# A change to a kernel

A Trainium2 kernel in raw Bass for eight cores. Each change is traced through the code before it is run; then its result is given, and at the end why.

## The inputs

From the reference program:

~~~python
kernel_name = 'mk_sandwich_d1_jaxref_1024_8476a2'
~~~

The reference program's inputs, by name, type and shape, before any split over the cores:

~~~text
L0_attn_x: float32 [2, 8192, 1024]
L0_attn_wq: float32 [1024, 1024]
L0_attn_wk: float32 [1024, 1024]
L0_attn_wv: float32 [1024, 1024]
L0_attn_wg: float32 [1024, 1024]
L0_attn_wo: float32 [1024, 1024]
L0_ffn_gate_w: float32 [16, 1024]
L0_ffn_gate_b: float32 [16]
L0_ffn_We1: float32 [16, 1024, 512]
L0_ffn_be1: float32 [16, 512]
L0_ffn_We2: float32 [16, 512, 1024]
L0_ffn_be2: float32 [16, 1024]
L0_ffn_We3: float32 [16, 1024, 512]
L0_ffn_be3: float32 [16, 512]
L0_ffn_ws1: float32 [1024, 1024]
L0_ffn_bs1: float32 [1024]
L0_ffn_ws2: float32 [1024, 1024]
L0_ffn_bs2: float32 [1024]
L0_ffn_ws3: float32 [1024, 1024]
L0_ffn_bs3: float32 [1024]
~~~

## The kernel

This version passes the check below. Parts that the changes do not touch are left out, as marked.

~~~python
from contextlib import ExitStack
import numpy as np
import ml_dtypes
import concourse.bass as bass
import concourse.mybir as mybir
from concourse.bass_utils import run_bass_kernel_spmd
F32 = mybir.dt.float32
BF16 = mybir.dt.bfloat16
I32 = mybir.dt.int32
AF = mybir.ActivationFunctionType
ALU = mybir.AluOpType
AX = mybir.AxisListType
NCORE = 8
B, S, D = 2, 8192, 1024
H, DH = 16, 64
E, INTER = 16, 512
WROW = 12 * D + 16
EPS = 1e-5
ROPE_BASE = 10000.0
SPLIT = ((2, 19), (19, 17), (36, 15), (51, 13))
ROWS = 64 * 128
NOX = max(no for _, no in SPLIT)
NTILEX, NLOADX = 2 * NOX + E - 1, NOX + E - 1
NCAST = 60
NX = 7
SBUF_BASE = 16512
SBUF_END = 229376
class Arena:
    def __init__(self, nc, base=SBUF_BASE):
        self.nc = nc
        self.off = base
    def alloc(self, name, shape, dtype, align=64):
        per_part = int(np.prod(shape[1:])) * mybir.dt.size(dtype)
        self.off = (self.off + align - 1) // align * align
        t = self.nc.alloc_sbuf_tensor_at(name, list(shape), dtype, offset=self.off)
        self.off += per_part
        assert self.off <= SBUF_END, f"SBUF overflow at {name}: {self.off}"
        return t
class Plan:
    def __init__(self, np_, no):
        self.NP, self.NO = np_, no
        self.GT = np_ + no
        self.NTILE, self.NLOAD = 2 * no + E - 1, no + E - 1
        self.NS1 = 8 * ((no + 3) // 4)
        self.NCB = (no + 7) // 8
    def first_tile(self, k):
        return 2 * k if k <= self.NO else k + self.NO
    def ntiles(self, k):
        return 2 if k < self.NO else 1
    def tile_of(self, k):
        return self.first_tile(k + 1) - 1
    def load_of(self, i):
        return (i // 2, i % 2) if i < 2 * self.NO else (i - self.NO, 0)
    def xf(self, g):
        return (g + self.NP % 2) // 2 % 2, (g + self.NP % 2) % 2
    def alone(self, t):
        return t == self.NO - 1 and t % 2 == 0
    def width(self, tb):
        return 128 * min(4, self.NO - 4 * tb)
    def casts(self, step):
        prefix = [3 if self.NP < 4 else int(g > 3 and g % 3 > 0) for g in range(self.NP)]
        rest = NCAST - sum(prefix) - (self.NO - 5)
        marks = [sum(prefix[:g]) for g in range(self.NP)]
        marks += [sum(prefix) + rest * t // self.NO for t in range(self.NO + 1)] + [NCAST]
        return range(marks[step], marks[step + 1])
    def k_half(self, g, hf):
        return 2 * g + hf if g < self.NP else 2 * self.NP + 4 * (g - self.NP) + 2 + hf
    def q_half(self, t, hf):
        return 2 * self.NP + 4 * t + hf
    def own_unit(self, t, i):
        if t >= self.NO:
            return 4 * self.NP + 8 + 10 * (self.NO - 1) + i - 8
        return 4 * self.NP + (8 + 10 * (t - 1) if t else 0) + i
    def emptied(self, u):
        if u < 4 * self.NP:
            g, j = u // 4, u % 4
            return ("rope_rdy", self.k_half(g, j) + 1) if j < 2 else ("v_ev", 2 * g + j - 1)
        o = u - 4 * self.NP
        t, i = (0, o) if o < 8 else ((o - 8) // 10 + 1, (o - 8) % 10)
        if t >= self.NO:
            t, i = self.NO, i + 8
# ... lines 82 to 91 left out
PLANS = [Plan(*counts) for counts in SPLIT]
def build_nc():
    nc = bass.Bass("TRN2", target_bir_lowering=False)
    def din(name, shape, dt=F32):
        return nc.dram_tensor(name, list(shape), dt, kind="ExternalInput").ap()
    place_in = din("place", [1, 1], I32)
    x_all = din("x_all", [ROWS, D])
    w_in = {n: din(n, [D, D]) for n in ("wq", "wk", "wv", "wg", "wo")}
    gate_wT = din("gate_wT", [D, E])
    wpk = din("wpk", [E * 128, 12 * D])
# ... lines 102 to 104 left out
    eb_in = din("eb", [E * 128, 8])
# ... lines 106 to 108 left out
    rcf_in = din("rcf", [128, 400])
    rcb_in = din("rcb", [128, 424], BF16)
    out_t = nc.dram_tensor("out", [NOX * 128, D], F32, kind="ExternalOutput").ap()
    xscr = nc.dram_tensor("xscr", [NOX * 128, D], F32, kind="Internal").ap()
    xrow = nc.dram_tensor("xrow", [NOX * 128, D], BF16, kind="Internal").ap()
    st = nc.dram_tensor("st", [E * 128, WROW], BF16, kind="Internal").ap()
    sst = nc.dram_tensor("sst", [3, D, D], BF16, kind="Internal").ap()
    ydr = nc.dram_tensor("ydr", [NOX * 256, D], F32, kind="Internal").ap()
    A = Arena(nc)
# ... lines 118 to 130 left out
    xt = A.alloc("xt", [128, NX, D], F32)
    a_sb = A.alloc("a_sb", [128, D], F32)
    xln = A.alloc("xln", [128, 2, D], BF16)
# ... lines 134 to 143 left out
    KB = 1024
    SLOT = 2 * WROW + 32
    HB = 64 * KB
    SB = HB + NOX * 2 * KB
# ... lines 148 to 150 left out
    rcb = A.alloc("rcb_sb", [128, 424], BF16)
    rcf = A.alloc("rcf_sb", [128, 400], F32)
# ... lines 153 to 159 left out
    xln2 = A.alloc("xln2", [128, D], BF16)
# ... lines 161 to 171 left out
    rn3 = A.alloc("rn3", [128, 3], F32, align=32)
    def over(name, shape, dtype, at):
        return nc.alloc_sbuf_tensor_at(name, list(shape), dtype, offset=attn_base + at)
# ... lines 175 to 224 left out
    PU = [nc.alloc_psum_tensor(f"PU{i}", [128, 512], F32) for i in range(3)]
    PS = [nc.alloc_psum_tensor(f"PS{i}", [128, 512], F32) for i in range(2)]
    PT = nc.alloc_psum_tensor("PT", [128, 8, 128], BF16)
    PC = nc.alloc_psum_tensor("PC", [128, 512], F32)
    PO = nc.alloc_psum_tensor("PO", [128, 512], F32)
# ... lines 230 to 232 left out
    SPAIR = [(PU[0], PU[1]), (PU[2], PS[0]), (PS[1], PT_f)]
    PY = [PS[0], PS[1], PO]
    ZPAIR = [(PU[0], PU[1]), (PU[2], PT_f), (PS[0], PS[1]), (PC, PO)]
    def PUa(u):
        return PU[u % 3].ap().rearrange("p (c n) -> p c n", n=128)
    def PUv(u):
        return PU[u % 3].ap().rearrange("p (c n) -> p c n", n=256)
    xa_t = x_all.rearrange("(t p) d -> p t d", p=128)
    xs_t = xscr.rearrange("(t p) d -> p t d", p=128)
    o_t = out_t.rearrange("(t p) d -> p t d", p=128)
    xr_t = xrow.rearrange("(t p) d -> p t d", p=128)
    y_t = ydr.rearrange("(t j p) d -> p t j d", j=2, p=128)
    names = (
        ["ld_place", "ld_const", "ld_rc", "ld_eb", "ld_gw", "cast_b2", "cast_s", "cast_e", "s0_rdy", "mhalf_rdy",
         "ld_wk", "ld_wv", "ld_wg", "ld_wq", "ld_wo",
         "ld_x0", "ld_x1", "ld_x2", "ld_x3", "ld_x4", "ld_x5", "ld_x6", "ld_kc0", "ld_kc1", "ld_kc2", "ld_kc3",
         "mv1", "ve1", "rs1", "nm1", "xln_rdy", "tx_mm", "tx_ev", "mv2", "ve2", "rs2", "nm2", "an_rdy",
         "x2_rdy", "mv3", "ve3", "rs3", "nm3", "xln2_rdy", "tx2_mm", "tx2_ev", "st_x",
         "k_mm", "q_mm", "q_sc", "v_mm", "g_mm", "w_mm", "rope_rdy", "rope_add", "v_ev", "g_ev", "w_ev",
         "xg0_rdy", "st_mm", "s_ev", "tq_mm", "tq_ev", "tk_mm", "tk_ev", "sc_mm", "mk_rdy", "av_mm", "m_rdy",
         "spill0", "spill1", "ld_s1", "ld_s3", "ld_s2", "gl_mm", "lg_rdy", "ex_rdy", "mb_rdy", "rk_mm",
         "pos_rdy", "ab_rdy", "tb_mm", "tix_rdy", "lix_rdy", "cb_mm", "cb_ev",
         "s1_mm", "s3_mm", "sil_rdy", "hs_rdy", "ld_xg0", "ld_xg1", "ld_xg2", "ld_xg3", "xt_mm", "xt_ev",
         "ld_w0", "ld_w1", "ld_w2", "ld_w3",
# ... lines 257 to 259 left out
    with ExitStack() as ctx:
        s = {n: ctx.enter_context(nc.semaphore(n)) for n in names}
        block = ctx.enter_context(nc.Block())
        ld_x = [s["ld_x0"], s["ld_x1"], s["ld_x2"], s["ld_x3"], s["ld_x4"], s["ld_x5"], s["ld_x6"]]
        ld_kc = [s["ld_kc0"], s["ld_kc1"], s["ld_kc2"], s["ld_kc3"]]
        spill = [s["spill0"], s["spill1"]]
        ld_xg = [s["ld_xg0"], s["ld_xg1"], s["ld_xg2"], s["ld_xg3"]]
        ld_w = [s["ld_w0"], s["ld_w1"], s["ld_w2"], s["ld_w3"]]
        st_y = [s["st_y0"], s["st_y1"], s["st_y2"], s["st_y3"]]
        ld_yg = [s["ld_yg0"], s["ld_yg1"], s["ld_yg2"], s["ld_yg3"]]
        ld_xo = [s["ld_xo0"], s["ld_xo1"], s["ld_xo2"]]
        st_o = [s["st_o0"], s["st_o1"], s["st_o2"]]
        def sync_program(sp, p):
            NP, NO, GT, NTILE, tile_of, k_half, q_half = p.NP, p.NO, p.GT, p.NTILE, p.tile_of, p.k_half, p.q_half
            for dst, srct in ((ident[:, :], ident_in[:, :]), (causal[:, :], causal_in[:, :])):
                sp.dma_start(out=dst, in_=srct).then_inc(s["ld_const"], 16)
            def load_x(g):
                old = g - NX
                if old >= NP:
                    sp.wait_ge(spill[(old - NP) % 2], 16 * ((old - NP) // 2 + 1))
                    sp.wait_ge(s["xln2_rdy"], old - NP + 1)
                elif old >= 0:
                    sp.wait_ge(s["xln_rdy"], old + 1)
                sp.dma_start(out=xt[:, g % NX, :], in_=xa_t[:, g, :]).then_inc(ld_x[g % NX], 16)
            def load_tab(g):
                if g >= 4:
                    sp.wait_ge(s["v_ev"], 2 * (g - 4) + 2)
                    sp.wait_ge(s["rope_rdy"], k_half(g - 4, 1) + 1)
                sp.dma_start(out=kcs[:, g % 4, :], in_=kcs_in[g, :, :]).then_inc(ld_kc[g % 4], 16)
            for g in range(3):
                load_x(g)
            load_tab(0)
            load_tab(1)
            sp.dma_start(out=st[:, 12 * D:WROW].bitcast(F32), in_=eb_in[:, :]).then_inc(s["ld_eb"], 16)
            load_x(3)
            load_x(4)
            sp.dma_start(out=rcb[:, :], in_=rcb_in[:, :]).then_inc(s["ld_rc"], 16)
            sp.dma_start(out=rcf[:, :], in_=rcf_in[:, :]).then_inc(s["ld_rc"], 16)
            for g in range(NP):
                load_x(g + 5)
                load_tab(g + 2)
            for t in range(NO + 2):
                g = NP + t
                if t >= 1 and g + 4 < GT:
                    load_x(g + 4)
                if g + 2 < GT:
                    load_tab(g + 2)
                if t >= 2:
                    sp.wait_ge(s["x2_rdy"], t - 1)
                    sp.dma_start(out=xs_t[:, t - 2, :], in_=xt[:, (g - 2) % NX, :]).then_inc(spill[t % 2], 16)
                    sp.wait_ge(s["xln2_rdy"], t - 1)
                    sp.dma_start(out=xr_t[:, t - 2, :], in_=xln2[:, :]).then_inc(s["st_x"], 16)
                if t == NO - 1:
                    sp.wait_ge(s["cast_s"], 96)
                    sp.wait_ge(s["g_mm"], 2 * NO)
                    sp.dma_start(out=ws1_sb[:, :, :], in_=sst[0, :, :].rearrange("(c p) i -> p c i", p=128)).then_inc(s["ld_s1"], 16)
                    sp.wait_ge(s["q_mm"], 2 * NO)
                    sp.dma_start(out=ws3_sb[:, :, :], in_=sst[1, :, :].rearrange("(c p) i -> p c i", p=128)).then_inc(s["ld_s3"], 16)
                    sp.wait_ge(s["k_mm"], 2 * GT)
                    sp.dma_start(out=ws2_sb[:, :, :], in_=sst[2, :, :].rearrange("(c p) i -> p c i", p=128)).then_inc(s["ld_s2"], 16)
            sp.wait_ge(s["y_mm"], 2 * (tile_of((p.NLOAD - 1) // 4 * 4) + 1))
            def load_y(t):
                if t >= 4:
                    sp.wait_ge(s["acc_rdy"], t - 3)
                sp.dma_start(out=yg[:, t % 4, :, :], in_=y_t[:, t, :, :]).then_inc(ld_yg[t % 4], 16)
# ... lines 325 to 343 left out
        bound_x = nc.gpsimd.alloc_register("last_token")
        bound_y = nc.gpsimd.alloc_register("last_y")
        def gpsimd_program(pool, p):
            NP, NO, GT, NTILE, NLOAD, NS1 = p.NP, p.NO, p.GT, p.NTILE, p.NLOAD, p.NS1
            first_tile, tile_of, k_half, q_half = p.first_tile, p.tile_of, p.k_half, p.q_half
            def cast_half(n, hf, done):
                src = w_in[n].rearrange("(c p) o -> p c o", p=128)
                pool.dma_start(out=wsb[n][:, :, hf * 512:(hf + 1) * 512],
                               in_=src[:, :, hf * 512:(hf + 1) * 512]).then_inc(done, 16)
            def cast_weight(n, done):
                cast_half(n, 0, done)
                cast_half(n, 1, done)
            def cast_next(n):
                if n < 6:
                    cast_half(("wg", "wq", "wo")[n // 2], n % 2, s[("ld_wg", "ld_wq", "ld_wo")[n // 2]])
                elif n < 12:
                    cast_shared(n - 6)
                else:
                    cast_expert(n - 12)
            def cast_shared(n):
                hs = slice(n % 2 * 512, (n % 2 + 1) * 512)
                pool.dma_start(out=sst[n // 2, hs, :], in_=(ws1, ws3, ws2)[n // 2][hs, :]).then_inc(s["cast_s"], 16)
            def cast_expert(n):
                e, l = n // 3, n % 3
                rows = slice(e * 128, (e + 1) * 128)
                src = wpk[rows, l * 4 * D:(l + 1) * 4 * D]
                dst = st[rows, l * 4 * D:(l + 1) * 4 * D]
                pool.dma_start(out=dst, in_=src).then_inc(s["cast_e"], 16)
            def root(n, mv, rn, done_ve, done_rs, done_nm):
                pool.tensor_scalar(rn[:, 2:3], mv[:, 1:2], EPS, None, ALU.add).then_inc(done_ve, 1)
                pool.wait_ge(done_ve, n + 1)
                pool.tensor_tensor(rn[:, 0:1], rn[:, 2:3], mhalf[:, :], ALU.pow).then_inc(done_rs, 1)
                pool.wait_ge(done_rs, n + 1)
                pool.tensor_scalar(rn[:, 1:2], mv[:, 0:1], rn[:, 0:1], -1.0, ALU.mult, ALU.mult).then_inc(done_nm, 1)
            def root1(g):
                pool.wait_ge(s["mv1"], g + 1)
                if g >= 4:
                    pool.wait_ge(s["xln_rdy"], g - 3)
                root(g, mv1[:, g % 4, :], rn1[:, g % 4, :], s["ve1"], s["rs1"], s["nm1"])
            def k_sum(g, hf):
                n = k_half(g, hf)
                pool.wait_ge(s["rope_rdy"], n + 1)
                if g >= 2:
                    pool.wait_ge(s["st_mm"], g - 1)
                pool.tensor_tensor(k_tm[:, g % 2, hf * 512:(hf + 1) * 512], ropeA[:, n % 2, :], ropeB[:, n % 2, :],
                                   ALU.add).then_inc(s["rope_add"], 1)
            def q_sum(t, hf):
                n = q_half(t, hf)
                pool.wait_ge(s["rope_rdy"], n + 1)
                if t:
                    pool.wait_ge(s["tq_mm"], t)
                pool.tensor_tensor(q_tm[:, hf * 512:(hf + 1) * 512], ropeA[:, n % 2, :], ropeB[:, n % 2, :],
                                   ALU.add).then_inc(s["rope_add"], 1)
            pool.memset(mhalf[:, :], -0.5).then_inc(s["mhalf_rdy"], 1)
            cast_weight("wk", s["ld_wk"])
            cast_weight("wv", s["ld_wv"])
            pool.dma_start(out=gateT[:, :, :], in_=gate_wT.rearrange("(c p) e -> p c e", p=128)).then_inc(s["ld_gw"], 16)
            pool.wait_ge(s["mhalf_rdy"], 1)
            for g in range(4):
                root1(g)
            for g in range(NP):
                k_sum(g, 0)
                root1(g + 4)
                k_sum(g, 1)
                for n in p.casts(g):
                    cast_next(n)
            for t in range(NO + 2):
# ... lines 411 to 419 left out
                if t >= 2:
                    pool.wait_ge(s["an_rdy"], t - 1)
                    x = xt[:, (g - 2) % NX, :]
                    pool.tensor_tensor(x, x, a_sb[:, :], ALU.add).then_inc(s["x2_rdy"], 1)
                if t < NO:
                    k_sum(g, 0)
                if t >= 2:
                    pool.wait_ge(s["mv3"], t - 1)
                    if t >= 3:
                        pool.wait_ge(s["xln2_rdy"], t - 2)
                    root(t - 2, mv3[:, :], rn3[:, :], s["ve3"], s["rs3"], s["nm3"])
                if t < NO:
                    k_sum(g, 1)
# ... lines 433 to 436 left out
            def gather_tile(i):
                if i >= 4:
                    pool.wait_ge(s["xt_mm"], i - 3)
                pool.indirect_dma_start(out=xg[:, i % 4, :], out_offset=None, in_=xrow[0:NO * 128, :],
                                        in_offset=bass.IndirectOffsetOnAxis(ap=tix[:, i:i + 1], axis=0),
                                        bounds_check=bound_x, oob_is_err=False).then_inc(ld_xg[i % 4], 16)
            def gather_weights(k):
                if k >= 4:
                    pool.wait_ge(s["y_mm"], 2 * (tile_of(k - 4) + 1))
                elif k >= 2:
                    pool.wait_ge(s["s3_mm"], NS1)
                pool.indirect_dma_start(out=wslot[k % 4][:, :], out_offset=None, in_=st[:, :],
                                        in_offset=bass.IndirectOffsetOnAxis(ap=lix[:, k:k + 1], axis=0),
                                        bounds_check=bound, oob_is_err=False).then_inc(ld_w[k % 4], 16)
            def store_y(i):
                pool.wait_ge(s["y_ev"], 2 * i + 2)
                pool.indirect_dma_start(out=ydr[0:NO * 256, :], in_=y_sb[i % 4][:, :], in_offset=None,
                                        out_offset=bass.IndirectOffsetOnAxis(ap=yix[:, i:i + 1], axis=0),
                                        bounds_check=bound_y, oob_is_err=False).then_inc(st_y[i % 4], 16)
            def root4(t):
                pool.wait_ge(s["mv4"], t + 1)
                if t >= 3:
                    pool.wait_ge(s["yn_rdy"], t - 2)
                root(t, mv4[:, t % 3, :], rn4[:, t % 3, :], s["ve4"], s["rs4"], s["nm4"])
            pool.wait_ge(s["st_x"], 16 * NO)
            for i in range(2):
                pool.wait_ge(spill[i], 16 * len(range(i, NO, 2)))
# ... lines 464 to 468 left out
            pool.reg_mov(bound_y, NO * 256 - 1)
            pool.wait_ge(s["v_mm"], 2 * GT)
            pool.memset(xg[:, :, :], 0.0).then_inc(s["xg0_rdy"], 1)
            pool.wait_ge(s["xg0_rdy"], 1)
            pool.wait_ge(s["cast_e"], 48 * E)
            pool.wait_ge(s["ld_eb"], 16)
            pool.wait_ge(s["st_x"], 16 * NO)
            pool.wait_ge(s["lix_rdy"], 1)
            pool.wait_ge(s["tix_rdy"], 1)
# ... lines 478 to 497 left out
        def tensor_program(pe, p):
# ... lines 499 to 502 left out
            def bank_for(u):
                if u >= 3:
                    done, count = emptied(u - 3)
                    pe.wait_ge(s[done], count)
                return PU[u % 3]
            def transpose8(src, done):
                for c in range(8):
                    last = pe.transpose(PT[:, c, :], src[:, c * 128:(c + 1) * 128], ident[:, :])
                last.then_inc(done, 1)
            def x_transposes(g):
                pe.wait_ge(s["xln_rdy"], g + 1)
                transpose8(xln[:, g % 2, :], s["tx_mm"])
            def project(u, g, w, hf, done):
                bank = bank_for(u)
                pair, side = p.xf(g)
                for c in range(8):
                    last = pe.matmul(bank[:, :], xfm[:, pair, c, side * 128:(side + 1) * 128],
                                     wsb[w][:, c, hf * 512:(hf + 1) * 512], start=(c == 0), stop=(c == 7))
                last.then_inc(done, 1)
            def gates(t, i):
                g = NP + t
                bank = bank_for(own_unit(t, i))
                nf, nt = (4, 128) if p.alone(t) else (2, 256)
                for j in range(nf):
                    f = 4 * i + j if p.alone(t) else 4 * (t % 2) + 2 * i + j
                    for c in range(8):
                        last = pe.matmul(bank[:, j * nt:(j + 1) * nt], wsb["wg"][:, c, f * 128:(f + 1) * 128],
                                         xfm[:, p.xf(g)[0], c, 0:nt], start=(c == 0), stop=(c == 7))
                last.then_inc(s["g_mm"], 1)
            def state(g):
                pe.wait_ge(s["rope_add"], k_half(g, 1) + 1)
                pe.wait_ge(s["v_ev"], 2 * g + 2)
                if g >= NP:
                    pe.wait_ge(s["s_ev"], g - NP + 1)
                for c in range(8):
                    last = pe.matmul(PS[c // 4][:, c % 4 * 128:(c % 4 + 1) * 128], k_tm[:, g % 2, c * 128:(c + 1) * 128],
                                     v_tm[:, g % 2, c * 128:(c + 1) * 128], start=(g == 0 and c % 4 == 0),
                                     stop=(g >= NP - 1), skip_group_check=True)
                last.then_inc(s["st_mm"], 1)
            def scores(tl, i):
                if i == 0:
                    pe.wait_ge(s["tq_ev"], tl + 1)
                    pe.wait_ge(s["tk_ev"], tl + 1)
                if tl or i:
                    pe.wait_ge(s["mk_rdy"], 4 * tl + i)
                r = 64 * (i % 2)
                for j in range(4):
                    c = 4 * (i // 2) + j
                    last = pe.matmul(PC[:, j * 128:(j + 1) * 128], k_fm[r:r + 64, c, :], q_fm[r:r + 64, c, :],
                                     start=True, stop=True)
                last.then_inc(s["sc_mm"], 1)
# ... lines 554 to 575 left out
            def mix(tl, hf):
                bank = bank_for(own_unit(tl + 1, 8 + hf))
                pe.wait_ge(s["m_rdy"], 2 * tl + 2)
                for c in range(8):
                    last = pe.matmul(bank[:, :], m_fm[:, c, :], wsb["wo"][:, c, hf * 512:(hf + 1) * 512],
                                     start=(c == 0), stop=(c == 7))
                last.then_inc(s["w_mm"], 1)
            x_transposes(0)
            pe.wait_ge(s["tx_ev"], 1)
            x_transposes(1)
            pe.wait_ge(s["ld_wk"], 32)
            for g in range(NP):
                pe.wait_ge(s["tx_ev"], g + 1)
                project(4 * g, g, "wk", 0, s["k_mm"])
                project(4 * g + 1, g, "wk", 1, s["k_mm"])
                pe.wait_ge(s["tx_ev"], g + 2)
                x_transposes(g + 2)
                if g:
                    state(g - 1)
                else:
                    pe.wait_ge(s["ld_wv"], 32)
                project(4 * g + 2, g, "wv", 0, s["v_mm"])
                project(4 * g + 3, g, "wv", 1, s["v_mm"])
            pe.wait_ge(s["ld_wg"], 32)
            for t in range(NO + 2):
                g = NP + t
                live = t < NO
                attend = 1 <= t <= NO
                if live:
                    pe.wait_ge(s["tx_ev"], min(NP + t // 2 * 2 + 2, NP + NO))
                    gates(t, 0)
                if attend:
# ... lines 608 to 613 left out
                if t == 0:
                    pe.wait_ge(s["ld_wq"], 32)
                if live:
                    project(own_unit(t, 2), g, "wq", 0, s["q_mm"])
# ... lines 618 to 625 left out
                if live:
                    project(own_unit(t, 4), g, "wk", 0, s["k_mm"])
                if attend:
                    outputs(t - 1, 3)
                if live:
                    project(own_unit(t, 5), g, "wk", 1, s["k_mm"])
                    state(g - 1)
                    project(own_unit(t, 6), g, "wv", 0, s["v_mm"])
                if t < NO - 2:
                    if t == 0:
                        pe.wait_ge(s["tx_ev"], g + 2)
                    elif t < 3:
                        pe.wait_ge(s["tk_ev"], t)
                    else:
                        pe.wait_ge(s["tx2_ev"], t - 2)
                    x_transposes(g + 2)
                if live:
                    project(own_unit(t, 7), g, "wv", 1, s["v_mm"])
                    pe.wait_ge(s["rope_add"], q_half(t, 1) + 1)
                    if t < NO - 2:
                        pe.wait_ge(s["tx_ev"], g + 3)
                    else:
                        pe.wait_ge(s["tx2_ev"], t - 2)
                    transpose8(q_tm, s["tq_mm"])
                if t == 1:
                    pe.wait_ge(s["ld_wo"], 32)
                if attend:
                    mix(t - 1, 0)
# ... lines 654 to 656 left out
                    transpose8(k_tm[:, g % 2, :], s["tk_mm"])
                if attend:
                    mix(t - 1, 1)
                if t >= 2:
                    pe.wait_ge(s["xln2_rdy"], t - 1)
                    if live:
                        pe.wait_ge(s["tk_ev"], t + 1)
                    else:
                        pe.wait_ge(s["tx2_ev"], t - 2)
                    transpose8(xln2, s["tx2_mm"])
            pe.wait_ge(s["ld_gw"], 16)
            pe.wait_ge(s["tx2_ev"], NO)
            pe.wait_ge(s["mk_rdy"], 4 * NO)
            for t in range(NO):
                for c in range(8):
                    last = pe.matmul(PC[:, t * E:(t + 1) * E], Xln2_fm[:, c, t * 128:(t + 1) * 128], gateT[:, c, :],
                                     start=(c == 0), stop=(c == 7))
            last.then_inc(s["gl_mm"], 1)
            def shared_first(n):
                tb, ic = n // 8, n % 8
                if n >= 3:
                    pe.wait_ge(s["hs_rdy"], n - 2)
                b1, b3 = SPAIR[n % 3]
                for bank, w, done in ((b1, ws1_sb, "s1_mm"), (b3, ws3_sb, "s3_mm")):
                    for c in range(8):
                        last = pe.matmul(bank[:, 0:p.width(tb)], w[:, c, ic * 128:(ic + 1) * 128],
                                         Xln2_fm[:, c, tb * 512:tb * 512 + p.width(tb)], start=(c == 0), stop=(c == 7))
                    last.then_inc(s[done], 1)
            def ranks():
                pe.wait_ge(s["mb_rdy"], 1)
                pe.wait_ge(s["m_rdy"], 2 * NO)
                ro = PO[:, 0:(NO + 1) * E].rearrange("p (t e) -> p t e", e=E)
                for t in range(NO):
                    pe.matmul(ro[:, t + 1:NO + 1, :], ones_sq[:, :], mb[:, t, None, :].broadcast_to([128, NO - t, E]),
                              start=(t == 0), stop=False, skip_group_check=True)
                pe.matmul(ro[:, 0:NO, :], upper[:, :], mb[:, :, :], start=False, stop=True,
                          skip_group_check=True).then_inc(s["rk_mm"], 1)
            def slot_table():
                pe.wait_ge(s["ab_rdy"], 1)
                for m in range(2 * NO):
                    last = pe.matmul(PC[:, 0:2 * NTILE], rowhot[:, m, :], tilehot[:, m, 0:2 * NTILE], start=(m == 0),
                                     stop=(m == 2 * NO - 1))
                last.then_inc(s["tb_mm"], 1)
            def combine_transposes(r):
                pe.wait_ge(s["pos_rdy"], 1)
                if r:
                    pe.wait_ge(s["cb_ev"], r)
                for t in range(min(8, NO - 8 * r)):
                    last = pe.transpose(PO_b[0:E + 1, t, :], w17[:, 8 * r + t, 0:E + 1], ident[:, :])
                last.then_inc(s["cb_mm"], 1)
# ... lines 707 to 714 left out
            def tile_transposes(i):
                pe.wait_ge(ld_xg[i % 4], 16 * (i // 4 + 1))
                if i >= 2:
                    pe.wait_ge(s["xt_ev"], i - 1)
                bank = (PT, PC_b)[i % 2]
                for c in range(8):
                    last = pe.transpose(bank[:, c, :], xg[:, i % 4, c * 128:(c + 1) * 128], ident[:, :])
                last.then_inc(s["xt_mm"], 1)
# ... lines 723 to 781 left out
        def scalar_program(act, p):
            NP, NO, GT, NLOAD, NS1 = p.NP, p.NO, p.GT, p.NLOAD, p.NS1
            first_tile, ntiles, load_of, own_unit = p.first_tile, p.ntiles, p.load_of, p.own_unit
            def norm1(g):
                act.wait_ge(s["nm1"], g + 1)
                if g >= 2:
                    act.wait_ge(s["tx_mm"], g - 1)
                act.activation(xln[:, g % 2, :], xt[:, g % NX, :], AF.Identity, bias=rn1[:, g % 4, 1:2],
                               scale=rn1[:, g % 4, 0:1]).then_inc(s["xln_rdy"], 1)
            def x_evict(g):
                act.wait_ge(s["tx_mm"], g + 1)
                pair, side = p.xf(g)
                act.activation(xfm[:, pair, :, side * 128:(side + 1) * 128], PT[:, :, :],
                               AF.Identity).then_inc(s["tx_ev"], 1)
            norm1(0)
            norm1(1)
# ... lines 798 to 803 left out
            for t in range(NO + 2):
                g = NP + t
                if t < NO:
                    for i in range(2):
# ... lines 808 to 811 left out
                        if p.alone(t):
                            act.activation(g_fm[:, t // 2 % 2, 4 * i:4 * i + 4, 0:128], PUa(own_unit(t, i)),
                                           AF.Silu).then_inc(s["g_ev"], 1)
                        else:
                            act.activation(g_fm[:, t // 2 % 2, f:f + 2, :], PUv(own_unit(t, i)),
                                           AF.Silu).then_inc(s["g_ev"], 1)
                if t >= 1 and g + 2 < GT:
                    norm1(g + 2)
                if t >= 2:
                    act.wait_ge(s["nm2"], t - 1)
                    act.activation(a_sb[:, :], a_sb[:, :], AF.Identity, bias=rn2[:, 1:2],
                                   scale=rn2[:, 0:1]).then_inc(s["an_rdy"], 1)
                if t < NO:
# ... lines 825 to 827 left out
                    for o in range(2):
                        for b in range(2):
                            r = slice(64 * o, 64 * o + 64)
                            src = PS[b].ap().rearrange("p (c n) -> p c n", n=128)[r, :, r]
                            last = act.activation(S_bf[r, 4 * b:4 * b + 4, r], src, AF.Identity)
                    last.then_inc(s["s_ev"], 1)
                if t < NO - 2:
                    x_evict(g + 2)
                if t < NO:
                    act.wait_ge(s["tq_mm"], t + 1)
                    act.activation(q_fm[:, :, :], PT[:, :, :], AF.Identity).then_inc(s["tq_ev"], 1)
                if t >= 2:
                    act.wait_ge(s["nm3"], t - 1)
                    if t >= 3:
                        act.wait_ge(s["tx2_mm"], t - 2)
                        act.wait_ge(s["st_x"], 16 * (t - 2))
                    act.activation(xln2[:, :], xt[:, (g - 2) % NX, :], AF.Identity, bias=rn3[:, 1:2],
                                   scale=rn3[:, 0:1]).then_inc(s["xln2_rdy"], 1)
                if 1 <= t <= NO:
                    if t >= 2:
                        act.wait_ge(s["x2_rdy"], t - 1)
                    act.wait_ge(s["w_mm"], 2 * t - 1)
                    act.activation(a_sb[:, 0:512], PU[own_unit(t, 8) % 3][:, :], AF.Identity).then_inc(s["w_ev"], 1)
                if t < NO:
                    act.wait_ge(s["tk_mm"], t + 1)
                    act.activation(k_fm[:, :, :], PT[:, :, :], AF.Identity).then_inc(s["tk_ev"], 1)
                if 1 <= t <= NO:
                    act.wait_ge(s["w_mm"], 2 * t)
                    act.activation(a_sb[:, 512:1024], PU[own_unit(t, 9) % 3][:, :], AF.Identity).then_inc(s["w_ev"], 1)
                if t >= 2:
                    act.wait_ge(s["tx2_mm"], t - 1)
                    act.activation(Xln2_fm[:, :, (t - 2) * 128:(t - 1) * 128], PT[:, :, :],
                                   AF.Identity).then_inc(s["tx2_ev"], 1)
            act.wait_ge(s["lg_rdy"], 1)
            act.activation(pr_s[:, 0:NO, :], lg_s[:, 0:NO, :], AF.Exp).then_inc(s["ex_rdy"], 1)
            act.wait_ge(s["ld_rc"], 32)
            for n in range(NS1):
                act.wait_ge(s["s1_mm"], n + 1)
# ... lines 866 to 868 left out
                act.activation(sil[:, n % 2, 0:wd], SPAIR[n % 3][0][:, 0:wd], AF.Silu,
                               bias=bsh[:, n % 8:n % 8 + 1]).then_inc(s["sil_rdy"], 1)
            def combine_evict(r):
                act.wait_ge(s["cb_mm"], r + 1)
                nt = min(8, NO - 8 * r)
                act.activation(comb_fm[0:E + 1, r * 1024:r * 1024 + nt * 128].rearrange("p (t n) -> p t n", n=128),
                               PO_b[0:E + 1, 0:nt, :], AF.Identity).then_inc(s["cb_ev"], 1)
            def tile_evict(i):
                k, j = load_of(i)
                act.wait_ge(s["xt_mm"], i + 1)
                if k >= 2:
                    act.wait_ge(s["e_mm"], 4 * (k - 1))
                act.activation(xT[:, k % 2, :, j * 128:(j + 1) * 128], (PT, PC_b)[i % 2][:, :, :],
                               AF.Identity).then_inc(s["xt_ev"], 1)
            combine_evict(0)
            for i in range(first_tile(1)):
# ... lines 885 to 887 left out
            for k in range(NLOAD):
                nt = 128 * ntiles(k)
                b1 = wslot[k % 4][:, 12 * D:WROW].bitcast(F32)
                for ic in range(4):
# ... lines 892 to 895 left out
                    act.activation(sil[:, n % 2, 0:nt], PU[n % 3][:, 0:nt], AF.Silu,
                                   bias=b1[:, ic:ic + 1]).then_inc(s["esil_rdy"], 1)
                if k + 1 < NLOAD:
                    for i in range(first_tile(k + 1), first_tile(k + 2)):
# ... lines 900 to 904 left out
        def vector_program(v, p):
# ... lines 906 to 908 left out
            def ordered(inst):
                seq[0] += 1
                inst.then_inc(s["dve_seq"], 1)
            def after_own():
                v.wait_ge(s["dve_seq"], seq[0])
            v.memset(S_bf[:, :, :], 0.0).then_inc(s["s0_rdy"], 1)
            v.wait_ge(s["ld_const"], 32)
            def moments(src, bn, mv, done):
                v.bn_stats(bn[:, 0, :], src[:, 0:512])
                ordered(v.bn_stats(bn[:, 1, :], src[:, 512:1024]))
                after_own()
                v.bn_aggr(mv, bn).then_inc(done, 1)
            def moments1(g):
                v.wait_ge(ld_x[g % NX], 16 * (g // NX + 1))
                if g >= 4:
                    v.wait_ge(s["nm1"], g - 3)
                moments(xt[:, g % NX, :], bn1[:, g % 2, :, :], mv1[:, g % 4, :], s["mv1"])
            def rotate(n, bank, cos, sin):
                if n >= 2:
                    v.wait_ge(s["rope_add"], n - 1)
                v.tensor_tensor(ropeA[:, n % 2, :].rearrange("p (h s d) -> p h s d", s=2, d=32),
                                bank.ap().rearrange("p (h s d) -> p h s d", s=2, d=32), cos, ALU.mult)
                v.tensor_tensor(ropeB[:, n % 2, :].rearrange("p (h s d) -> p h s d", s=2, d=32),
                                bank.ap().rearrange("p (h s d) -> p h s d", s=2, d=32)[:, :, ::-1, :], sin,
                                ALU.mult).then_inc(s["rope_rdy"], 1)
            def k_rotate(g, u, hf):
                v.wait_ge(s["k_mm"], 2 * g + hf + 1)
                if hf == 0:
                    v.wait_ge(ld_kc[g % 4], 16 * (g // 4 + 1))
                tab = kcs[:, g % 4, :]
                rotate(k_half(g, hf), PU[u % 3], tab[:, None, None, 0:32].broadcast_to([128, 8, 2, 32]),
                       tab[:, None, 32:96].rearrange("p o (s d) -> p o s d", s=2).broadcast_to([128, 8, 2, 32]))
            def q_rotate(t, hf):
                v.wait_ge(s["q_mm"], 2 * t + hf + 1)
                g = NP + t
                if hf == 0:
                    v.wait_ge(ld_kc[g % 4], 16 * (g // 4 + 1))
                bank, tab = PU[own_unit(t, 2 + hf) % 3], kcs[:, g % 4, :]
                heads = bank.ap().rearrange("p (h d) -> p h d", d=DH)
                v.tensor_tensor(heads, heads, tab[:, 112 + 8 * hf:120 + 8 * hf][:, :, None].broadcast_to([128, 8, DH]),
                                ALU.mult).then_inc(s["q_sc"], 1)
                v.wait_ge(s["q_sc"], 2 * t + hf + 1)
                rotate(q_half(t, hf), bank, tab[:, None, None, 0:32].broadcast_to([128, 8, 2, 32]),
                       tab[:, None, 32:96].rearrange("p o (s d) -> p o s d", s=2).broadcast_to([128, 8, 2, 32]))
            def v_scale(g, u, hf):
                v.wait_ge(s["v_mm"], 2 * g + hf + 1)
                if g >= 2:
                    v.wait_ge(s["st_mm"], g - 1)
                v.tensor_tensor(v_tm[:, g % 2, hf * 512:(hf + 1) * 512].rearrange("p (h d) -> p h d", d=DH),
                                PU[u % 3].ap().rearrange("p (h d) -> p h d", d=DH),
                                kcs[:, g % 4, 96 + 8 * hf:104 + 8 * hf][:, :, None].broadcast_to([128, 8, DH]),
                                ALU.mult).then_inc(s["v_ev"], 1)
            def mask(tl, i):
                v.wait_ge(s["sc_mm"], 4 * tl + i + 1)
                if 4 * tl + i >= 2:
                    v.wait_ge(s["av_mm"], 4 * tl + i - 1)
                v.tensor_tensor(masked[:, i % 2, :].rearrange("p (h n) -> p h n", n=128),
                                PC.ap().rearrange("p (h n) -> p h n", n=128),
                                causal[:, None, :].broadcast_to([128, 4, 128]), ALU.mult).then_inc(s["mk_rdy"], 1)
            def gated(tl, hf):
                v.wait_ge(s["av_mm"], 4 * tl + 2 * hf + 2)
                v.wait_ge(s["g_ev"], 2 * tl + hf + 1 if p.alone(tl) else 2 * (tl // 2 * 2 + hf) + 2)
                v.tensor_tensor(m_fm[:, 4 * hf:4 * hf + 4, :], PO.ap().rearrange("p (c n) -> p c n", n=128),
                                g_fm[:, tl // 2 % 2, 4 * hf:4 * hf + 4, tl % 2 * 128:(tl % 2 + 1) * 128],
                                ALU.mult).then_inc(s["m_rdy"], 1)
# ... lines 974 to 1029 left out
            def over_e(col):
                return col[:, :, None].broadcast_to(te)
            def over_t(row):
                return row[:, None, :].broadcast_to(te)
            def step(inst):
                ordered(inst)
                after_own()
            def route_max():
                v.wait_ge(s["gl_mm"], 1)
                step(v.tensor_reduce(c16[:, 0, :], logits, AX.X, ALU.max))
                v.tensor_tensor(lg[:, :, :], logits, over_e(c16[:, 0, :]), ALU.subtract).then_inc(s["lg_rdy"], 1)
            def route_softmax():
                v.wait_ge(s["ex_rdy"], 1)
                step(v.tensor_reduce(c16[:, 1, :], pr[:, :, :], AX.X, ALU.add))
                step(v.reciprocal(c16[:, 2, :], c16[:, 1, :]))
                step(v.tensor_tensor(pr[:, :, :], pr[:, :, :], over_e(c16[:, 2, :]), ALU.mult))
                step(v.tensor_tensor(sc[:, :, :], pr[:, :, :], over_t(rc_gb), ALU.add))
            def route_groups():
                g4 = sc.rearrange("p t (g a b) -> p (t g) a b", a=2, b=2)
                hi, lo = g64[:, 0:2, :].rearrange("p a n -> p n a"), g64[:, 2:4, :].rearrange("p a n -> p n a")
                v.tensor_tensor(hi, g4[:, :, :, 0], g4[:, :, :, 1], ALU.max)
                step(v.tensor_tensor(lo, g4[:, :, :, 0], g4[:, :, :, 1], ALU.min))
                v.tensor_tensor(g64[:, 4, :], g64[:, 0, :], g64[:, 1, :], ALU.max)
                v.tensor_tensor(g64[:, 5, :], g64[:, 0, :], g64[:, 1, :], ALU.min)
                step(v.tensor_tensor(g64[:, 6, :], g64[:, 2, :], g64[:, 3, :], ALU.max))
                step(v.tensor_tensor(g64[:, 5, :], g64[:, 5, :], g64[:, 6, :], ALU.max))
                step(v.tensor_tensor(g64[:, 7, :], g64[:, 4, :], g64[:, 5, :], ALU.add))
# ... lines 1057 to 1069 left out
            def route_best(hot):
                step(v.tensor_reduce(c16[:, 3, :], sk[:, :, :], AX.X, ALU.max))
                step(v.tensor_tensor(val[:, :, :], sk[:, :, :], over_e(c16[:, 3, :]), ALU.is_equal))
                step(v.scalar_tensor_tensor(val[:, :, :], val[:, :, :], -100.0, over_t(rc_iota), ALU.mult, ALU.add))
                step(v.tensor_reduce(c16[:, 4, :], val[:, :, :], AX.X, ALU.min))
                step(v.tensor_tensor(hot[:, :, :], val[:, :, :], over_e(c16[:, 4, :]), ALU.is_equal))
            def route_second():
                step(v.scalar_tensor_tensor(sk[:, :, :], oh1[:, :, :], -3e30, sk[:, :, :], ALU.mult, ALU.add))
                route_best(oh2)
            def route_weights():
                step(v.tensor_tensor(sk[:, :, :], oh1[:, :, :], oh2[:, :, :], ALU.add))
                v.tensor_copy(mb[:, :, :], sk[:, :, :]).then_inc(s["mb_rdy"], 1)
                v.tensor_tensor(w17[:, 0:NO, 0:E], sk[:, :, :], pr[:, :, :], ALU.mult)
                v.tensor_tensor(lg[:, :, :], oh1[:, :, :], pr[:, :, :], ALU.mult)
                step(v.tensor_tensor(val[:, :, :], oh2[:, :, :], pr[:, :, :], ALU.mult))
                v.tensor_reduce(wts[:, 0:NO, 0], lg[:, :, :], AX.X, ALU.add)
                step(v.tensor_reduce(wts[:, 0:NO, 1], val[:, :, :], AX.X, ALU.add))
# ... lines 1087 to 1100 left out
            def route_places():
                v.tensor_scalar(one1[:, 1:2], one1[:, 0:1], -float(NO), 0.0, ALU.add, ALU.max)
                step(v.tensor_scalar(u_e, O_e, one1[:, 0:1], None, ALU.add))
                v.tensor_scalar(tmp16, u_e, float(NO), None, ALU.add)
                step(v.tensor_scalar(id_o, u_e, 2.0, None, ALU.mult))
                step(v.tensor_tensor(id_o, id_o, tmp16, ALU.min))
                v.tensor_scalar(thr, p_e, 256.0, None, ALU.mult)
                v.tensor_scalar(base, P_e, 256.0, None, ALU.mult)
                step(v.tensor_scalar(id_o, id_o, one1[:, 1:2], None, ALU.add))
                step(v.scalar_tensor_tensor(delta, id_o, 128.0, thr, ALU.mult, ALU.subtract))
                step(v.tensor_tensor(delta, delta, base, ALU.subtract))
# ... lines 1112 to 1127 left out
            def route_rowhot(q):
                m, n = 8 * q, min(8, 2 * NO - 8 * q)
                v.tensor_tensor(rowhot[:, m:m + n, :], rc_i128[:, None, :].broadcast_to([128, n, 128]),
                                prow_b[:, m:m + n, None].broadcast_to([128, n, 128]), ALU.is_equal)
            def route_tilehot():
                step(v.tensor_tensor(tileq[:, :, :], rc_i128[:, None, 0:NTILE].broadcast_to([128, 2 * NO, NTILE]),
                                     ptile_b[:, :, None].broadcast_to([128, 2 * NO, NTILE]), ALU.is_equal))
                v.tensor_scalar(tilehot[:, 0:2 * NO, 0:NTILE], tileq[:, :, :], rc_p, None, ALU.mult)
                v.tensor_tensor(tilehot[:, 0:2 * NO, NTILE:2 * NTILE], tileq[:, :, :],
                                rc_tv[:, :, None].broadcast_to([128, 2 * NO, NTILE]), ALU.mult).then_inc(s["ab_rdy"], 1)
# ... lines 1138 to 1167 left out
                step(v.tensor_tensor(row, row, mtf[:, 1, :], ALU.add))
                step(v.tensor_scalar(mti[:, 1, :], mti[:, 0, :], 1, None, ALU.logical_shift_right))
                step(v.tensor_copy(mtf[:, 0, :], mti[:, 1, :]))
                step(v.scalar_tensor_tensor(row, mtf[:, 0, :], 128.0, row, ALU.mult, ALU.add))
                step(v.tensor_tensor(mtf[:, 2, :], mtf[:, 2, :], mtf[:, 1, :], ALU.add))
                v.tensor_copy(yix[:, 0:NTILE], mtf[:, 2, :])
                v.tensor_copy(tix[:, 0:NTILE], row).then_inc(s["tix_rdy"], 1)
            for i in range(2):
                v.wait_ge(spill[i], 16 * len(range(i, NO, 2)))
            v.wait_ge(s["ld_rc"], 32)
            v.memset(w17[:, 0:NO, E:E + 1], 1.0)
            route_max()
            for n in range(NS1):
                v.wait_ge(s["s3_mm"], n + 1)
                v.wait_ge(s["sil_rdy"], n + 1)
                tb, ic = n // 8, n % 8
                wd = p.width(tb)
                v.scalar_tensor_tensor(h_sh[:, ic, tb * 512:tb * 512 + wd], SPAIR[n % 3][1][:, 0:wd], bsh[:, 8 + ic:9 + ic],
                                       sil[:, n % 2, 0:wd], ALU.add, ALU.mult).then_inc(s["hs_rdy"], 1)
# ... lines 1187 to 1234 left out
            def residual(t):
                v.wait_ge(s["yn_rdy"], t + 1)
                v.wait_ge(ld_xo[t % 3], 16 * (t // 3 + 1))
                v.tensor_tensor(xo[:, t % 3, :], xo[:, t % 3, :], acc[:, t % 3, :], ALU.add).then_inc(s["fin_rdy"], 1)
# ... lines 1239 to 1259 left out
        def _(sp):
            sp.dma_start(out=place_sb[:, :], in_=place_in[:, :]).then_inc(s["ld_place"], 16)
            sp.wait_ge(s["ld_place"], 16)
            place = sp.value_load(place_sb[0:1, 0:1])
            for i, plan in enumerate(PLANS):
                with sp.If(place == i):
                    sync_program(sp, plan)
        @block.gpsimd
        def _(pool):
            pool.reg_mov(bound, E * 128 - 1)
            pool.wait_ge(s["ld_place"], 16)
            place = pool.value_load(place_sb[0:1, 0:1])
            for i, plan in enumerate(PLANS):
                with pool.If(place == i):
                    gpsimd_program(pool, plan)
        @block.tensor
        def _(pe):
            pe.wait_ge(s["ld_place"], 16)
            place = pe.value_load(place_sb[0:1, 0:1])
            for i, plan in enumerate(PLANS):
                with pe.If(place == i):
                    tensor_program(pe, plan)
        @block.scalar
        def _(act):
            act.wait_ge(s["ld_place"], 16)
            place = act.value_load(place_sb[0:1, 0:1])
            for i, plan in enumerate(PLANS):
                with act.If(place == i):
                    scalar_program(act, plan)
        @block.vector
        def _(v):
            v.wait_ge(s["ld_place"], 16)
            place = v.value_load(place_sb[0:1, 0:1])
            for i, plan in enumerate(PLANS):
                with v.If(place == i):
                    vector_program(v, plan)
# ... lines 1296 to 1315 left out
    rcf = np.zeros((128, 400), dtype=np.float32)
# ... lines 1317 to 1326 left out
    rcb = np.zeros((128, 424), dtype=ml_dtypes.bfloat16)
# ... lines 1328 to 1331 left out
    return dict(rcf=rcf, rcb=rcb)
_NC_CACHE = {}
def kernel(L0_attn_x, L0_attn_wq, L0_attn_wk, L0_attn_wv, L0_attn_wg, L0_attn_wo,
# ... lines 1335 to 1337 left out
    X = np.ascontiguousarray(np.asarray(L0_attn_x, dtype=np.float32))
    def transposed(w):
        return np.ascontiguousarray(np.asarray(w, dtype=np.float32).T)
# ... lines 1341 to 1378 left out
~~~

## The check

Each version is built for the chip and then run in the instruction-level simulator with its race detector on. The run must end, and the outputs must be finite and agree with the reference within bounds. A version can fail by a data race, a semaphore race, a deadlock, NaN or inf, wrong values, a read of memory that it has not written, or a refusal by the build. The simulator fills memory that was never written with NaN and refuses most reads of bytes that still belong to an earlier tile.

## Change 1, to the kernel above

~~~diff
--- before.py
+++ after.py
@@ -61,7 +61,7 @@
         prefix = [3 if self.NP < 4 else int(g > 3 and g % 3 > 0) for g in range(self.NP)]
         rest = NCAST - sum(prefix) - (self.NO - 5)
         marks = [sum(prefix[:g]) for g in range(self.NP)]
-        marks += [sum(prefix) + rest * t // self.NO for t in range(self.NO + 1)] + [NCAST]
+        marks += [sum(prefix) + rest * min(t, self.NO - 1) // (self.NO - 1) for t in range(self.NO + 1)] + [NCAST]
         return range(marks[step], marks[step + 1])
     def k_half(self, g, hf):
         return 2 * g + hf if g < self.NP else 2 * self.NP + 4 * (g - self.NP) + 2 + hf
@@ -244,7 +244,7 @@
     y_t = ydr.rearrange("(t j p) d -> p t j d", j=2, p=128)
     names = (
         ["ld_place", "ld_const", "ld_rc", "ld_eb", "ld_gw", "cast_b2", "cast_s", "cast_e", "s0_rdy", "mhalf_rdy",
-         "ld_wk", "ld_wv", "ld_wg", "ld_wq", "ld_wo",
+         "ld_wk0", "ld_wk1", "ld_wv0", "ld_wv1", "ld_wg", "ld_wq", "ld_wo",
          "ld_x0", "ld_x1", "ld_x2", "ld_x3", "ld_x4", "ld_x5", "ld_x6", "ld_kc0", "ld_kc1", "ld_kc2", "ld_kc3",
          "mv1", "ve1", "rs1", "nm1", "xln_rdy", "tx_mm", "tx_ev", "mv2", "ve2", "rs2", "nm2", "an_rdy",
          "x2_rdy", "mv3", "ve3", "rs3", "nm3", "xln2_rdy", "tx2_mm", "tx2_ev", "st_x",
@@ -269,6 +269,8 @@
         ld_yg = [s["ld_yg0"], s["ld_yg1"], s["ld_yg2"], s["ld_yg3"]]
         ld_xo = [s["ld_xo0"], s["ld_xo1"], s["ld_xo2"]]
         st_o = [s["st_o0"], s["st_o1"], s["st_o2"]]
+        def normed(p, t):
+            return xln2[:, :] if t < p.NO - 2 else xln[:, t % 2, :]
         def sync_program(sp, p):
             NP, NO, GT, NTILE, tile_of, k_half, q_half = p.NP, p.NO, p.GT, p.NTILE, p.tile_of, p.k_half, p.q_half
             for dst, srct in ((ident[:, :], ident_in[:, :]), (causal[:, :], causal_in[:, :])):
@@ -290,14 +292,14 @@
                 load_x(g)
             load_tab(0)
             load_tab(1)
-            sp.dma_start(out=st[:, 12 * D:WROW].bitcast(F32), in_=eb_in[:, :]).then_inc(s["ld_eb"], 16)
             load_x(3)
             load_x(4)
-            sp.dma_start(out=rcb[:, :], in_=rcb_in[:, :]).then_inc(s["ld_rc"], 16)
-            sp.dma_start(out=rcf[:, :], in_=rcf_in[:, :]).then_inc(s["ld_rc"], 16)
             for g in range(NP):
                 load_x(g + 5)
                 load_tab(g + 2)
+            sp.dma_start(out=rcb[:, :], in_=rcb_in[:, :]).then_inc(s["ld_rc"], 16)
+            sp.dma_start(out=rcf[:, :], in_=rcf_in[:, :]).then_inc(s["ld_rc"], 16)
+            sp.dma_start(out=st[:, 12 * D:WROW].bitcast(F32), in_=eb_in[:, :]).then_inc(s["ld_eb"], 16)
             for t in range(NO + 2):
                 g = NP + t
                 if t >= 1 and g + 4 < GT:
@@ -308,7 +310,7 @@
                     sp.wait_ge(s["x2_rdy"], t - 1)
                     sp.dma_start(out=xs_t[:, t - 2, :], in_=xt[:, (g - 2) % NX, :]).then_inc(spill[t % 2], 16)
                     sp.wait_ge(s["xln2_rdy"], t - 1)
-                    sp.dma_start(out=xr_t[:, t - 2, :], in_=xln2[:, :]).then_inc(s["st_x"], 16)
+                    sp.dma_start(out=xr_t[:, t - 2, :], in_=normed(p, t - 2)).then_inc(s["st_x"], 16)
                 if t == NO - 1:
                     sp.wait_ge(s["cast_s"], 96)
                     sp.wait_ge(s["g_mm"], 2 * NO)
@@ -350,9 +352,6 @@
                 src = w_in[n].rearrange("(c p) o -> p c o", p=128)
                 pool.dma_start(out=wsb[n][:, :, hf * 512:(hf + 1) * 512],
                                in_=src[:, :, hf * 512:(hf + 1) * 512]).then_inc(done, 16)
-            def cast_weight(n, done):
-                cast_half(n, 0, done)
-                cast_half(n, 1, done)
             def cast_next(n):
                 if n < 6:
                     cast_half(("wg", "wq", "wo")[n // 2], n % 2, s[("ld_wg", "ld_wq", "ld_wo")[n // 2]])
@@ -395,8 +394,10 @@
                 pool.tensor_tensor(q_tm[:, hf * 512:(hf + 1) * 512], ropeA[:, n % 2, :], ropeB[:, n % 2, :],
                                    ALU.add).then_inc(s["rope_add"], 1)
             pool.memset(mhalf[:, :], -0.5).then_inc(s["mhalf_rdy"], 1)
-            cast_weight("wk", s["ld_wk"])
-            cast_weight("wv", s["ld_wv"])
+            cast_half("wk", 0, s["ld_wk0"])
+            cast_half("wk", 1, s["ld_wk1"])
+            cast_half("wv", 0, s["ld_wv0"])
+            cast_half("wv", 1, s["ld_wv1"])
             pool.dma_start(out=gateT[:, :, :], in_=gate_wT.rearrange("(c p) e -> p c e", p=128)).then_inc(s["ld_gw"], 16)
             pool.wait_ge(s["mhalf_rdy"], 1)
             for g in range(4):
@@ -583,18 +584,23 @@
             x_transposes(0)
             pe.wait_ge(s["tx_ev"], 1)
             x_transposes(1)
-            pe.wait_ge(s["ld_wk"], 32)
             for g in range(NP):
                 pe.wait_ge(s["tx_ev"], g + 1)
+                if g == 0:
+                    pe.wait_ge(s["ld_wk0"], 16)
                 project(4 * g, g, "wk", 0, s["k_mm"])
+                if g == 0:
+                    pe.wait_ge(s["ld_wk1"], 16)
                 project(4 * g + 1, g, "wk", 1, s["k_mm"])
                 pe.wait_ge(s["tx_ev"], g + 2)
                 x_transposes(g + 2)
                 if g:
                     state(g - 1)
                 else:
-                    pe.wait_ge(s["ld_wv"], 32)
+                    pe.wait_ge(s["ld_wv0"], 16)
                 project(4 * g + 2, g, "wv", 0, s["v_mm"])
+                if g == 0:
+                    pe.wait_ge(s["ld_wv1"], 16)
                 project(4 * g + 3, g, "wv", 1, s["v_mm"])
             pe.wait_ge(s["ld_wg"], 32)
             for t in range(NO + 2):
@@ -663,7 +669,7 @@
                         pe.wait_ge(s["tk_ev"], t + 1)
                     else:
                         pe.wait_ge(s["tx2_ev"], t - 2)
-                    transpose8(xln2, s["tx2_mm"])
+                    transpose8(normed(p, t - 2), s["tx2_mm"])
             pe.wait_ge(s["ld_gw"], 16)
             pe.wait_ge(s["tx2_ev"], NO)
             pe.wait_ge(s["mk_rdy"], 4 * NO)
@@ -838,10 +844,12 @@
                     act.activation(q_fm[:, :, :], PT[:, :, :], AF.Identity).then_inc(s["tq_ev"], 1)
                 if t >= 2:
                     act.wait_ge(s["nm3"], t - 1)
-                    if t >= 3:
+                    if t - 2 >= NO - 2:
+                        act.wait_ge(s["tx_mm"], GT)
+                    elif t >= 3:
                         act.wait_ge(s["tx2_mm"], t - 2)
                         act.wait_ge(s["st_x"], 16 * (t - 2))
-                    act.activation(xln2[:, :], xt[:, (g - 2) % NX, :], AF.Identity, bias=rn3[:, 1:2],
+                    act.activation(normed(p, t - 2), xt[:, (g - 2) % NX, :], AF.Identity, bias=rn3[:, 1:2],
                                    scale=rn3[:, 0:1]).then_inc(s["xln2_rdy"], 1)
                 if 1 <= t <= NO:
                     if t >= 2:
@@ -1174,6 +1182,7 @@
                 v.tensor_copy(tix[:, 0:NTILE], row).then_inc(s["tix_rdy"], 1)
             for i in range(2):
                 v.wait_ge(spill[i], 16 * len(range(i, NO, 2)))
+            v.wait_ge(s["st_x"], 16 * NO)
             v.wait_ge(s["ld_rc"], 32)
             v.memset(w17[:, 0:NO, E:E + 1], 1.0)
             route_max()
~~~

### Trace

1. Hunks in order.
 - `casts`: the marks now use `rest * min(t, NO-1) // (NO-1)`, which shifts the cast schedule.
 - `names`: `ld_wk`, `ld_wv` become `ld_wk0/1`, `ld_wv0/1`.
 - `normed(p, t)`: `xln2` for t < NO-2, otherwise `xln[:, t % 2, :]`.
 - Sync: the eb, rcb and rcf loads move behind the prefix loop, and the `xr_t` store reads `normed`.
 - Pool: `cast_weight` is dropped and four `cast_half` calls take its place.
 - PE: the weight waits are split, and the transposes for `tx2_mm` read `normed`.
 - Act: for t-2 >= NO-2 it waits `tx_mm` >= GT; otherwise the old waits stay. It writes `normed`.
 - Vector: a wait on `st_x` >= 16*NO is added before the routing.

2. Casts. For (NP, NO) = (2, 19), prefix is [3, 3], sum 6, rest = 60-6-14 = 40. Marks are 0, 3, then 6 + 40*t//18 for t = 0..18 (6, 8, 10, ... 46), then 46 again at t=19, then 60. The list has 2+20+1 = 23 entries, so steps 0 to 21 index legally. Step 20 (t=18) is empty and step 21 issues the last 14. For (51, 13), the prefix sum is 47-15 = 32 and rest = 60-32-8 = 20; marks run 32 to 52, then 52, then 60. For (19, 17), 10 and 38; for (36, 15), 22 and 28. All are monotone and cover 0..59 once. Does a wait depend on a cast issued too late? `ld_wg`, `ld_wq`, `ld_wo` are casts 0 to 5, all in the prefix even for NP=2. The six shared casts reach `cast_s` 96; for NP=2, numbers 6 to 11 are issued by t=2, well before sync waits at t=NO-1. The casts carry no waits themselves, so issuing them a little earlier closes no cycle. The pool line calling `casts` in the own loop is left out.

3. Weight semaphores. `cast_half("wk", 0, s["ld_wk0"])` gives 16 on its own semaphore for columns 0..511, and `project(..., "wk", 0, ...)` reads `hf * 512:(hf + 1) * 512` with hf=0 after `ld_wk0` >= 16. The second half, and both halves of wv, match likewise. Each semaphore has one DMA, so 16 means that the data landed, as the Trainium skill says about DMA completion increments. Later projects for g >= 1 and the own loop sit behind these waits on PE's queue. No printed line still names `ld_wk` or `ld_wv`. Two more semaphores out of the 256 on the core, of which some are reserved: the visible list is near 130 names, so the bound is likely not reached.

4. Moved loads. Who reads rcb, rcf or the eb columns early? Act has `act.wait_ge(s["ld_rc"], 32)` before `bsh`; vector has `v.wait_ge(s["ld_rc"], 32)` before the routing; pool has `ld_eb` >= 16 before the weight gathers. Can the prefix loop block sync forever? `load_x(g+5)` waits `xln_rdy` of an old tile and `load_tab` waits `v_ev` and `rope_rdy`; these come from the prefix pipeline, which uses neither table. The eb DMA writes `st[:, 12*D:WROW]` and the casts write columns below 12*D, so the bytes are disjoint.

5. First use of xln for normalised tiles. At act t=NO, tile NO-2 goes to slot NO%2; at t=NO+1, tile NO-1 goes to the other slot. Is the slot still read by x transposes? `tx_mm` counts x_transposes(0), (1), then g+2 for g < NP, then t < NO-2: 2 + NP + (NO-2) = GT. Hence `tx_mm` >= GT means that all are done. It is reachable: the last is issued at t=NO-3 on PE, before anything that needs act's t=NO. The last `norm1` is at t=NO-3 on act too, long before in its own queue, and PE's last reads imply that it completed through `xln_rdy`.

6. Does removing the `tx2_mm` and `st_x` waits expose a buffer? Tile NO-3, in xln2, is the last one there; its write at t=NO-1 still waits `tx2_mm` NO-3 and `st_x` 16*(NO-3). Tiles NO-2 and NO-1 have one slot each, so neither overwrites another tile. PE and sync both read after `xln2_rdy` t-1, incremented by the same write. The operand form `xln[:, t % 2, :]` is the one `x_transposes` already passes, bf16 like xln2. `rn3` reuse is guarded by pool's `xln2_rdy` t-2 wait, and PT by the untouched `tk_ev` / `tx2_ev` waits.

7. Shared `st_x`. Stores NO-3, NO-2 and NO-1 can now be in flight together on one semaphore. Can an early completion satisfy an intermediate wait? The greatest remaining act wait is 16*(NO-3), at t=NO-1. Store NO-3 is issued only after `xln2_rdy` NO-2, which follows that wait, so only stores 0..NO-4 can fill it. All other printed waits are for 16*NO, the full total. Unordered completions are therefore harmless.

8. Longer life of xln. `over` lays later tensors onto the attention area, and the exact offsets are left out. Which later writers could meet sync's store DMA reading xln, or act's write at t=NO?
 - Vector's routing and `h_sh` writes: behind the new `v.wait_ge(s["st_x"], 16 * NO)`. Its total also implies that act's writes finished. PE's transposes are behind `gl_mm` before `route_max`; the `w17` memset precedes that, and whether w17 lies on xln is not printed, which is the thinnest spot.
 - Act's `pr_s` and `sil`: behind `lg_rdy`, which vector raises after its wait.
 - Pool's `xg`, gathers and later stores: behind its own `st_x` 16*NO.
 - Sync's `ws1`, `ws3`, `ws2` loads at t=NO-1: they wait on `g_mm`, `q_mm`, `k_mm`, the counts that free three weight buffers, 16 KiB each; HB = 64 KiB is just four such weights. They are not shown to reach xln.

9. On `w17` in step 8: vector's `spill` waits and `st_x` cover stores, but PE's last transpose raises only `tx2_mm`, for which vector does not wait. The old layout already had live data nearby, but that is no proof; a memset of column E only, with w17 allocated on an unseen line, gives no fault that can be shown.

10. Does the new vector wait deadlock? Store NO-1 needs `x2_rdy` NO and `xln2_rdy` NO; those need vector's `mv3` values, produced in vector's earlier loop. Sync's waits at t=NO-1 need PE's `k_mm` 2*GT, reached at PE's t=NO-1. No cycle appears.

11. Weighing: no fault follows from the printed lines. The riskiest new access is act's write of `xln` for the last two tiles, closed by `act.wait_ge(s["tx_mm"], GT)`, with its long store read closed by vector's `st_x` wait. A small risk remains in unseen overlay offsets, where a race would be the outcome. The forecast is a pass.

Verdict before the run: it passes the check (chance of passing: 85 in 100).

### Result

The version passed the check.

## Why change 1 passed

A near version failed with a data race:

~~~text
RaceCondition: Single-core race (core 0)
WRITE(g64_121) without proper synchronization with prior op READ(xln_61) that updates st_x to 304, but this WRITE only waited on st_x >= 288. The prior op is SDMA packets on HWDGE queue of SP (qSPDynamicHW) engines 0,1,2,3,4,5,6,7,8,9,10,11,12,13,14,15 (#88 on engine 0).
Prior Instruction I-338 :  SP DMACopy out=[dt.bfloat16@xrow_set+2359296:[[1024, 128], [1, 1024]]] in=[dt.bfloat16@xln_61_set:[[2048, 128], [1, 1024]]] queue=qSPDynamicHW mode=Copy oob_is_err=True cce_op=AluOpType.bypass single_packet=False ant_dge_precooked=True  update:S[st_x]+=16
[cut]
~~~

From that version to this one:

~~~diff
--- before.py
+++ after.py
@@ -1183,4 +1183,5 @@
             for i in range(2):
                 v.wait_ge(spill[i], 16 * len(range(i, NO, 2)))
+            v.wait_ge(s["st_x"], 16 * NO)
             v.wait_ge(s["ld_rc"], 32)
             v.memset(w17[:, 0:NO, E:E + 1], 1.0)
~~~

The riskiest change is that `normed` puts the last two normalised tiles in `xln`. The store `out=xr_t[:, t - 2, :], in_=normed(p, t - 2)` therefore reads `xln` until very late. The message shows vector's `g64_121` written over bytes of `xln_61` that this store still reads. In the kernel before the change every such store read `xln2`, so the last read of `xln` was PE's `x_transposes`.

The near version's message fits plan NO = 19. Its store goes to `xrow_set+2359296`; in elements that is 2304 rows, tile 18, the last tile and slot 0 of `xln`. It raises `st_x` to 304 = 16 * 19, while the write was ordered only after 288 = 16 * 18.

The `spill` waits do not cover it: they count the `xs_t` stores, and each `xr_t` store is issued after its own `xs_t` store. The Trainium skill says that DMA issue order on a queue gives no completion order. `gl_mm` shows only that PE has read the tile.

`v.wait_ge(s["st_x"], 16 * NO)` asks for the full 304, so every store has landed before `route_groups` writes `g64`. That rule comes from the code's counts and the message. Act's earlier write of `xln` is held by `act.wait_ge(s["tx_mm"], GT)`.

On a chip. No chip run of this version is shown, and a pass in the simulator leaves that open.

The trace in hindsight. The forecast was right. Step 8 decided it: it took vector's routing writes as the hazard and closed them with the new `st_x` wait, the line whose absence the near version's message punishes. Step 5's count recounts to 2 + NP + (NO - 2) = GT, and step 2's marks recount as stated.

Step 3 is false in "the visible list is near 130 names": the printed part of `names` has 100 before the change and 102 after it, with further lines left out. The conclusion against 256 is not shown by that count, though the version built.

Steps 8 and 9 rested on left-out overlay offsets. The message settles that `g64` lies over `xln`. The pass reports no race for `w17` or the `ws1_sb`, `ws3_sb`, `ws2_sb` loads; where `w17` lies stays unprinted.

To carry over. When a change moves a late DMA's source into another buffer, list every later tensor laid over that buffer and check that each first writer is ordered after that DMA's completion, for instance by a wait for the full count of that DMA's semaphore, itself or through an engine that has waited for it; the count of a store issued before it is not enough.
